# Second tower layer moved to split float32r products: hi/lo halves of the hidden activations and of W_top2, a reordered matmul loop, and retimed accumulate DMAs

A Trainium2 kernel in raw Bass, reviewed for correctness before it was run.

## The reference

~~~python
import numpy as np
import jax
import jax.numpy as jnp
def _softmax(x, axis=-1):
    return jax.nn.softmax(x, axis=axis)
def _gelu(x):
    return jax.nn.gelu(x, approximate=True)
def _silu(x):
    return jax.nn.silu(x)
def _sigmoid(x):
    return jax.nn.sigmoid(x)
def _layernorm(x, axis=-1, eps=1e-05):
    m = jnp.mean(x, axis=axis, keepdims=True)
    v = jnp.var(x, axis=axis, keepdims=True)
    return (x - m) / jnp.sqrt(v + eps)
def _scatter_add(tgt, idx, src, axis=0):
    return tgt.at[idx].add(src)
def _segment_sum(src, seg, n):
    return jax.ops.segment_sum(src, seg, n)
kernel_name = 'mk_dlrm_tower_d1_rec_r8_c82fa5'
def setup_inputs(seed: int=0):
    np.random.seed(seed)
    _w = jnp.asarray
    def _rec_inputs():
        import jax
        import jax.numpy as jnp
        _tk = jax.random.key(seed)
        dense_ctx = jax.random.normal(jax.random.fold_in(_tk, 190), (2048, 16), jnp.float32)
        ids = jnp.stack([jax.random.randint(jax.random.fold_in(_tk, 200 + f), (2048,), 0, v, jnp.int32) for f, v in enumerate([1000, 125000, 1250, 1250, 1250, 125000, 1000, 12500, 1250, 12500, 1000, 12500, 1000, 12500, 1000, 125000, 12500, 1000, 12500, 1250, 1250, 1250, 1000, 1000, 1000, 12500, 12500, 1000, 1250, 1000, 1250, 1000])], axis=1)
        tbl_0 = 0.05 * jax.random.normal(jax.random.fold_in(_tk, 500 + 0), (1000, 64), jnp.float32)
        tbl_1 = 0.05 * jax.random.normal(jax.random.fold_in(_tk, 500 + 1), (125000, 64), jnp.float32)
        tbl_2 = 0.05 * jax.random.normal(jax.random.fold_in(_tk, 500 + 2), (1250, 64), jnp.float32)
        tbl_3 = 0.05 * jax.random.normal(jax.random.fold_in(_tk, 500 + 3), (1250, 64), jnp.float32)
        tbl_4 = 0.05 * jax.random.normal(jax.random.fold_in(_tk, 500 + 4), (1250, 64), jnp.float32)
        tbl_5 = 0.05 * jax.random.normal(jax.random.fold_in(_tk, 500 + 5), (125000, 64), jnp.float32)
        tbl_6 = 0.05 * jax.random.normal(jax.random.fold_in(_tk, 500 + 6), (1000, 64), jnp.float32)
        tbl_7 = 0.05 * jax.random.normal(jax.random.fold_in(_tk, 500 + 7), (12500, 64), jnp.float32)
        tbl_8 = 0.05 * jax.random.normal(jax.random.fold_in(_tk, 500 + 8), (1250, 64), jnp.float32)
        tbl_9 = 0.05 * jax.random.normal(jax.random.fold_in(_tk, 500 + 9), (12500, 64), jnp.float32)
        tbl_10 = 0.05 * jax.random.normal(jax.random.fold_in(_tk, 500 + 10), (1000, 64), jnp.float32)
        tbl_11 = 0.05 * jax.random.normal(jax.random.fold_in(_tk, 500 + 11), (12500, 64), jnp.float32)
        tbl_12 = 0.05 * jax.random.normal(jax.random.fold_in(_tk, 500 + 12), (1000, 64), jnp.float32)
        tbl_13 = 0.05 * jax.random.normal(jax.random.fold_in(_tk, 500 + 13), (12500, 64), jnp.float32)
        tbl_14 = 0.05 * jax.random.normal(jax.random.fold_in(_tk, 500 + 14), (1000, 64), jnp.float32)
        tbl_15 = 0.05 * jax.random.normal(jax.random.fold_in(_tk, 500 + 15), (125000, 64), jnp.float32)
        tbl_16 = 0.05 * jax.random.normal(jax.random.fold_in(_tk, 500 + 16), (12500, 64), jnp.float32)
        tbl_17 = 0.05 * jax.random.normal(jax.random.fold_in(_tk, 500 + 17), (1000, 64), jnp.float32)
        tbl_18 = 0.05 * jax.random.normal(jax.random.fold_in(_tk, 500 + 18), (12500, 64), jnp.float32)
        tbl_19 = 0.05 * jax.random.normal(jax.random.fold_in(_tk, 500 + 19), (1250, 64), jnp.float32)
        tbl_20 = 0.05 * jax.random.normal(jax.random.fold_in(_tk, 500 + 20), (1250, 64), jnp.float32)
        tbl_21 = 0.05 * jax.random.normal(jax.random.fold_in(_tk, 500 + 21), (1250, 64), jnp.float32)
        tbl_22 = 0.05 * jax.random.normal(jax.random.fold_in(_tk, 500 + 22), (1000, 64), jnp.float32)
        tbl_23 = 0.05 * jax.random.normal(jax.random.fold_in(_tk, 500 + 23), (1000, 64), jnp.float32)
        tbl_24 = 0.05 * jax.random.normal(jax.random.fold_in(_tk, 500 + 24), (1000, 64), jnp.float32)
        tbl_25 = 0.05 * jax.random.normal(jax.random.fold_in(_tk, 500 + 25), (12500, 64), jnp.float32)
        tbl_26 = 0.05 * jax.random.normal(jax.random.fold_in(_tk, 500 + 26), (12500, 64), jnp.float32)
        tbl_27 = 0.05 * jax.random.normal(jax.random.fold_in(_tk, 500 + 27), (1000, 64), jnp.float32)
        tbl_28 = 0.05 * jax.random.normal(jax.random.fold_in(_tk, 500 + 28), (1250, 64), jnp.float32)
        tbl_29 = 0.05 * jax.random.normal(jax.random.fold_in(_tk, 500 + 29), (1000, 64), jnp.float32)
        tbl_30 = 0.05 * jax.random.normal(jax.random.fold_in(_tk, 500 + 30), (1250, 64), jnp.float32)
        tbl_31 = 0.05 * jax.random.normal(jax.random.fold_in(_tk, 500 + 31), (1000, 64), jnp.float32)
        _rk = jax.random.fold_in(_tk, 7)
        W_top1 = 0.0441942 * jax.random.normal(jax.random.fold_in(_tk, 801), (512, 512), jnp.float32)
        W_top2 = 0.0441942 * jax.random.normal(jax.random.fold_in(_tk, 802), (512, 256), jnp.float32)
        W_top3 = 0.0625 * jax.random.normal(jax.random.fold_in(_tk, 803), (256, 1), jnp.float32)
        b_top1 = jnp.zeros((512,), jnp.float32)
        b_top2 = jnp.zeros((256,), jnp.float32)
        return (dense_ctx, ids, tbl_0, tbl_1, tbl_2, tbl_3, tbl_4, tbl_5, tbl_6, tbl_7, tbl_8, tbl_9, tbl_10, tbl_11, tbl_12, tbl_13, tbl_14, tbl_15, tbl_16, tbl_17, tbl_18, tbl_19, tbl_20, tbl_21, tbl_22, tbl_23, tbl_24, tbl_25, tbl_26, tbl_27, tbl_28, tbl_29, tbl_30, tbl_31, W_top1, b_top1, W_top2, b_top2, W_top3)
    dense_ctx, ids, tbl_0, tbl_1, tbl_2, tbl_3, tbl_4, tbl_5, tbl_6, tbl_7, tbl_8, tbl_9, tbl_10, tbl_11, tbl_12, tbl_13, tbl_14, tbl_15, tbl_16, tbl_17, tbl_18, tbl_19, tbl_20, tbl_21, tbl_22, tbl_23, tbl_24, tbl_25, tbl_26, tbl_27, tbl_28, tbl_29, tbl_30, tbl_31, W_top1, b_top1, W_top2, b_top2, W_top3 = _rec_inputs()
    def _L0_rec_setup():
        import jax, jax.numpy as jnp
        import numpy as np
        NUM_FIELDS = 32
        BATCH = 2048
        EMBED_DIM = 64
        _pairs = np.array([(i, j) for i in range(NUM_FIELDS - 1) for j in range(i + 1, NUM_FIELDS)], dtype=np.int32)
        ROW = jnp.asarray(_pairs[:, 0])
        COL = jnp.asarray(_pairs[:, 1])
        key = jax.random.key(seed)
        x = jax.random.normal(key, (BATCH, NUM_FIELDS, EMBED_DIM), dtype=jnp.float32)
        return {'x': x}
    _L0_rec_all = _L0_rec_setup()
    _L0_rec_in = {k: v for k, v in _L0_rec_all.items() if k in ()}
    del _L0_rec_all
    return {'dense_ctx': dense_ctx, 'ids': ids, 'tbl_0': tbl_0, 'tbl_1': tbl_1, 'tbl_2': tbl_2, 'tbl_3': tbl_3, 'tbl_4': tbl_4, 'tbl_5': tbl_5, 'tbl_6': tbl_6, 'tbl_7': tbl_7, 'tbl_8': tbl_8, 'tbl_9': tbl_9, 'tbl_10': tbl_10, 'tbl_11': tbl_11, 'tbl_12': tbl_12, 'tbl_13': tbl_13, 'tbl_14': tbl_14, 'tbl_15': tbl_15, 'tbl_16': tbl_16, 'tbl_17': tbl_17, 'tbl_18': tbl_18, 'tbl_19': tbl_19, 'tbl_20': tbl_20, 'tbl_21': tbl_21, 'tbl_22': tbl_22, 'tbl_23': tbl_23, 'tbl_24': tbl_24, 'tbl_25': tbl_25, 'tbl_26': tbl_26, 'tbl_27': tbl_27, 'tbl_28': tbl_28, 'tbl_29': tbl_29, 'tbl_30': tbl_30, 'tbl_31': tbl_31, 'W_top1': W_top1, 'b_top1': b_top1, 'W_top2': W_top2, 'b_top2': b_top2, 'W_top3': W_top3}
def reference(dense_ctx, ids, tbl_0, tbl_1, tbl_2, tbl_3, tbl_4, tbl_5, tbl_6, tbl_7, tbl_8, tbl_9, tbl_10, tbl_11, tbl_12, tbl_13, tbl_14, tbl_15, tbl_16, tbl_17, tbl_18, tbl_19, tbl_20, tbl_21, tbl_22, tbl_23, tbl_24, tbl_25, tbl_26, tbl_27, tbl_28, tbl_29, tbl_30, tbl_31, W_top1, b_top1, W_top2, b_top2, W_top3):
    import jax
    import jax.numpy as jnp
    def _L0_rec_ref(x):
        import jax, jax.numpy as jnp
        import numpy as np
        NUM_FIELDS = 32
        BATCH = 2048
        EMBED_DIM = 64
        _pairs = np.array([(i, j) for i in range(NUM_FIELDS - 1) for j in range(i + 1, NUM_FIELDS)], dtype=np.int32)
        ROW = jnp.asarray(_pairs[:, 0])
        COL = jnp.asarray(_pairs[:, 1])
        s = jnp.sum(x, axis=-1)
        return s[:, ROW] * s[:, COL]
    e = jnp.stack([tbl_0[ids[:, 0]], tbl_1[ids[:, 1]], tbl_2[ids[:, 2]], tbl_3[ids[:, 3]], tbl_4[ids[:, 4]], tbl_5[ids[:, 5]], tbl_6[ids[:, 6]], tbl_7[ids[:, 7]], tbl_8[ids[:, 8]], tbl_9[ids[:, 9]], tbl_10[ids[:, 10]], tbl_11[ids[:, 11]], tbl_12[ids[:, 12]], tbl_13[ids[:, 13]], tbl_14[ids[:, 14]], tbl_15[ids[:, 15]], tbl_16[ids[:, 16]], tbl_17[ids[:, 17]], tbl_18[ids[:, 18]], tbl_19[ids[:, 19]], tbl_20[ids[:, 20]], tbl_21[ids[:, 21]], tbl_22[ids[:, 22]], tbl_23[ids[:, 23]], tbl_24[ids[:, 24]], tbl_25[ids[:, 25]], tbl_26[ids[:, 26]], tbl_27[ids[:, 27]], tbl_28[ids[:, 28]], tbl_29[ids[:, 29]], tbl_30[ids[:, 30]], tbl_31[ids[:, 31]]], axis=1)
    z = _L0_rec_ref(e)
    z = z.reshape(z.shape[0], -1)
    h = jnp.concatenate([z, dense_ctx], axis=1)
    h = jnp.maximum(h @ W_top1 + b_top1, 0.0)
    h = jnp.maximum(h @ W_top2 + b_top2, 0.0)
    y = h @ W_top3
    return y
_drawn_inputs = setup_inputs
def setup_inputs(seed=0):
    import zlib
    import numpy as np
    out = dict(_drawn_inputs(seed))
    spreads = {'b_top1': (0.0, 0.1), 'b_top2': (0.0, 0.1)}
    factors = {}
    for name, (base, spread) in spreads.items():
        noise = np.random.default_rng([zlib.crc32(name.encode()), seed]).standard_normal(out[name].shape)
        drawn = base * np.exp(spread * noise) if base else spread * noise
        out[name] = jnp.asarray(drawn.astype(out[name].dtype))
    for name, factor in factors.items():
        out[name] = (out[name] * factor).astype(out[name].dtype)
    return out
~~~

## The kernel before

This version passed the check below.

~~~python
from contextlib import ExitStack
import concourse.bass as bass
from concourse import mybir
P = 128
BATCH = 2048
FIELDS = 32
EMBED = 64
DENSE = 16
PAIRS = FIELDS * (FIELDS - 1) // 2
H1 = 512
H2 = 256
TILES = BATCH // P
K1 = (PAIRS + DENSE) // P
K2 = H1 // P
K3 = H2 // P
HALF = FIELDS // 2
RING = HALF - 1
VOCAB = [1000, 125000, 1250, 1250, 1250, 125000, 1000, 12500, 1250, 12500, 1000, 12500, 1000, 12500, 1000, 125000,
         12500, 1000, 12500, 1250, 1250, 1250, 1000, 1000, 1000, 12500, 12500, 1000, 1250, 1000, 1250, 1000]
SLOTS = [f for v in (1000, 1250, 12500, 125000) for f in range(FIELDS) if VOCAB[f] == v]
CHUNK_TILES = [2, 2, 3, 3, 3, 3]
CHUNK_SELECTED = [0, 0, 2, 4, 5, 5]
CHUNKS = len(CHUNK_TILES)
FIRST_TILE = [sum(CHUNK_TILES[:c]) for c in range(CHUNKS)]
CT = max(CHUNK_TILES)
CHUNK = CT * P
A_SLOTS = VOCAB.count(1000)
B_SLOTS = VOCAB.count(1250)
SMALL = A_SLOTS + B_SLOTS
MIDDLE = VOCAB.count(12500)
M_SEL = max(CHUNK_SELECTED)
A_GROUPS = A_SLOTS // 2
B_GROUPS = (B_SLOTS + 1) // 2
S_GROUPS = A_GROUPS + B_GROUPS
SEL_SLOTS = SMALL + M_SEL
LA, LB, LM = 16, 20, 98
A_COLS = A_GROUPS * LA
B_COLS = B_GROUPS * LB
S_COLS = A_COLS + B_COLS
V_SMALL = 2 * S_COLS
RS_COLS = S_COLS + M_SEL * LM
SHIFT = 17
MULTIPLIER = {LA: 16384, LB: 13108, LM: 2675}
for _length, _rows in ((LA, 1000), (LB, 1250), (LM, 12500)):
    assert (_rows >> 1) * MULTIPLIER[_length] < 1 << 24
    assert all(((r >> 1) * MULTIPLIER[_length]) >> SHIFT == r // _length for r in range(_rows))
HALF_ROW = EMBED // 2
BLOCKS = [("a", j * A_COLS // 2, A_COLS // 2) for j in range(2)]
BLOCKS += [("b", A_COLS + at, n) for at, n in ((0, 2 * B_COLS // 5), (2 * B_COLS // 5, 2 * B_COLS // 5),
                                               (4 * B_COLS // 5, B_COLS - 4 * B_COLS // 5))]
A_BLOCKS = 2
SMALL_BLOCKS = len(BLOCKS)
BLOCKS += [("m", S_COLS + m * LM, LM) for m in range(M_SEL)]
BLOCK_SLOTS = 4
BLOCK_VALUES = max(n * (HALF_ROW if kind == "m" else EMBED) for kind, _, n in BLOCKS)
ADD_AFTER = [39, 44, 56, 62, 72]
MIDDLE_SUMS = [(2, "before small picks", 0, 1), (2, "after small picks", 1, 2), (2, "before pairs", 2, 3), (3, "before small picks", 3, 4), (4, "before small picks", 4, 5)]
LOAD_AFTER_GATHERS = 1
CCE_VALUES = 2048
BY_HALF = (list(range(A_GROUPS)) + list(range(A_SLOTS, A_SLOTS + B_GROUPS))
           + list(range(A_GROUPS, A_SLOTS)) + list(range(A_SLOTS + B_GROUPS, SMALL)) + [None]
           + list(range(SMALL, SEL_SLOTS)))
W2_AT = 0
W3_AT = W2_AT + K2 * H2
B1_AT = W3_AT + K3
B2_AT = B1_AT + K2
ID_AT = B2_AT + K3
WEIGHT_COLS = ID_AT + P
GATHER_BUFFERS = 3
GATHERED = [CHUNK_TILES[c] * (FIELDS - SMALL - CHUNK_SELECTED[c]) for c in range(CHUNKS)]
GATHER_ROWS = [max(GATHERED[s::GATHER_BUFFERS]) for s in range(GATHER_BUFFERS)]
BANK = 512
BANKS = 3
BANK_ORDER = [(layer, c, m) for c in range(CHUNKS) for layer, n in (("l1", K2), ("l2", K3)) for m in range(n)]
BANK_USE = {use: n for n, use in enumerate(BANK_ORDER)}
def _small(c):
    return [("small", c, t) for t in range(CHUNK_TILES[c])]
def _middle(c):
    return [("middle", c, t) for t in range(CHUNK_TILES[c] if CHUNK_SELECTED[c] else 0)]
CANDIDATE_ORDER = [use for c in range(CHUNKS) for use in _small(c) + _middle(c)]
CANDIDATE_USE = {use: n for n, use in enumerate(CANDIDATE_ORDER)}
SMALL_SPLIT_STEPS = 2 * 2 * (3 + 2)
MIDDLE_SPLIT_STEPS = 3 + 2
def _middle_splits(c):
    return sum(m0 < CHUNK_SELECTED[c] for _, _, m0, _ in MIDDLE_SUMS)
def pair_order():
    return [(i, (i + d) % FIELDS) for d in range(1, HALF) for i in range(FIELDS)] + [
        (i, i + HALF) for i in range(HALF)]
def build_program(nc, ids, ids_by_slot, dense, w1, weights, multipliers, rows_a, rows_b, rows_m, tables, hi_dram, out):
    f32 = mybir.dt.float32
    f32r = mybir.dt.float32r
    bf16 = mybir.dt.bfloat16
    i32 = mybir.dt.int32
    ALU = mybir.AluOpType
    ACT = mybir.ActivationFunctionType
    AX = mybir.AxisListType
    with ExitStack() as stack:
        hold = stack.enter_context
        ids_sb = hold(nc.sbuf_tensor([P, TILES, FIELDS], i32))
        hi_int = hold(nc.sbuf_tensor([P, TILES, SEL_SLOTS], i32))
        lo = hold(nc.sbuf_tensor([P, TILES, SEL_SLOTS], f32))
        lo_small = hold(nc.sbuf_tensor([P, TILES, A_SLOTS + 2 * B_GROUPS], bf16))
        hi_by_slot = hold(nc.sbuf_tensor([len(BY_HALF), BATCH], bf16))
        multiplier = hold(nc.sbuf_tensor([len(BY_HALF), 1], f32))
        blocks = hold(nc.sbuf_tensor([P, BLOCK_SLOTS, BLOCK_VALUES], f32))
        row_sums = hold(nc.sbuf_tensor([P, RS_COLS], f32))
        rest = hold(nc.sbuf_tensor([P, RS_COLS], f32))
        small_parts = hold(nc.sbuf_tensor([P, 3, V_SMALL], bf16))
        middle_parts = hold(nc.sbuf_tensor([P, 3, M_SEL * LM], bf16))
        small_hot = hold(nc.sbuf_tensor([P, 2, S_GROUPS, CHUNK], bf16))
        middle_hot = hold(nc.sbuf_tensor([P, 2, M_SEL, CHUNK], bf16))
        lo_hot = hold(nc.sbuf_tensor([P, CT, V_SMALL], bf16))
        picked = hold(nc.sbuf_tensor([P, CT, V_SMALL], f32))
        picked_middle = hold(nc.sbuf_tensor([P, 2, M_SEL, LM], bf16))
        lane64 = hold(nc.sbuf_tensor([P, 1], f32))
        lane128 = hold(nc.sbuf_tensor([P, 1], f32))
        count_small = hold(nc.sbuf_tensor([P, V_SMALL], bf16))
        count_middle = hold(nc.sbuf_tensor([P, LM], f32))
        gathered = hold(nc.sbuf_tensor([P, sum(GATHER_ROWS), EMBED], f32))
        sums = hold(nc.sbuf_tensor([P, 2, CT, FIELDS + HALF], f32))
        dense_sb = hold(nc.sbuf_tensor([P, TILES, DENSE], f32))
        w_sb = hold(nc.sbuf_tensor([P, WEIGHT_COLS], f32))
        w1_hi = hold(nc.sbuf_tensor([P, K1, H1], f32r))
        w1_lo = hold(nc.sbuf_tensor([P, K1, H1], f32r))
        z = hold(nc.sbuf_tensor([P, 2, CT, PAIRS + DENSE], f32))
        zt_hi = hold(nc.sbuf_tensor([P, K1, CHUNK], f32r))
        zt_lo = hold(nc.sbuf_tensor([P, K1, CHUNK], f32r))
        hidden = hold(nc.sbuf_tensor([P, K2 + K3, CHUNK], f32))
        y_sb = hold(nc.sbuf_tensor([1, BATCH], f32))
        zt_ps = hold(nc.psum_tensor([P, 2, BANK], f32))
        bank_ps = hold(nc.psum_tensor([P, BANKS, BANK], f32))
        cand_ps = hold(nc.psum_tensor([P, 2, BANK], f32))
        y_ps = hold(nc.psum_tensor([1, BANK], f32))
        ids_loaded = hold(nc.semaphore("ids_loaded"))
        ids_by_slot_loaded = hold(nc.semaphore("ids_by_slot_loaded"))
        multipliers_loaded = hold(nc.semaphore("multipliers_loaded"))
        hi_stored = hold(nc.semaphore("hi_stored"))
        dense_loaded = hold(nc.semaphore("dense_loaded"))
        w1_loaded = hold(nc.semaphore("w1_loaded"))
        weights_loaded = hold(nc.semaphore("weights_loaded"))
        block_loaded = [hold(nc.semaphore(f"block_loaded_{s}")) for s in range(BLOCK_SLOTS)]
        block_added = [hold(nc.semaphore(f"block_added_{s}")) for s in range(BLOCK_SLOTS)]
        block_summed = hold(nc.semaphore("block_summed"))
        hi_spread = [hold(nc.semaphore(f"hi_spread_{s}")) for s in range(2)]
        constants_ready = hold(nc.semaphore("constants_ready"))
        parts_cleared = hold(nc.semaphore("parts_cleared"))
        hi_steps = hold(nc.semaphore("hi_steps"))
        lo_steps = hold(nc.semaphore("lo_steps"))
        hi_ready = hold(nc.semaphore("hi_ready"))
        split_steps = hold(nc.semaphore("split_steps"))
        hot_ready = hold(nc.semaphore("hot_ready"))
        lo_hot_ready = hold(nc.semaphore("lo_hot_ready"))
        candidates_ready = hold(nc.semaphore("candidates_ready"))
        candidates_read = hold(nc.semaphore("candidates_read"))
        rows_gathered = [hold(nc.semaphore(f"rows_gathered_{c}")) for c in range(CHUNKS)]
        small_summed = hold(nc.semaphore("small_summed"))
        rows_summed = hold(nc.semaphore("rows_summed"))
        sums_extended = hold(nc.semaphore("sums_extended"))
        w1_hi_ready = hold(nc.semaphore("w1_hi_ready"))
        w1_lo_ready = hold(nc.semaphore("w1_lo_ready"))
        z_ready = hold(nc.semaphore("z_ready"))
        dense_placed = hold(nc.semaphore("dense_placed"))
        z_transposed = hold(nc.semaphore("z_transposed"))
        zt_hi_ready = hold(nc.semaphore("zt_hi_ready"))
        zt_lo_ready = hold(nc.semaphore("zt_lo_ready"))
        bank_filled = hold(nc.semaphore("bank_filled"))
        bank_read = hold(nc.semaphore("bank_read"))
        y_filled = hold(nc.semaphore("y_filled"))
        y_read = hold(nc.semaphore("y_read"))
        y_stored = hold(nc.semaphore("y_stored"))
        block = hold(nc.Block())
        w2 = w_sb[:, W2_AT:W3_AT].rearrange("p (k m) -> p k m", k=K2)
        w3 = w_sb[:, W3_AT:B1_AT]
        b1 = w_sb[:, B1_AT:B2_AT]
        b2 = w_sb[:, B2_AT:ID_AT]
        identity = w_sb[:, ID_AT:ID_AT + P]
        slot_ids = z[0:len(BY_HALF)].rearrange("p b t k -> p (b t k)").bitcast(i32)
        w1_whole = hidden[:].rearrange("p k n -> p (k n)")[:, 0:K1 * H1]
        h1, h2 = hidden[:, 0:K2], hidden[:, K2:K2 + K3]
        def gathered_rows(c):
            first = sum(GATHER_ROWS[:c % GATHER_BUFFERS])
            return gathered[:, first:first + GATHERED[c], :].rearrange("p (t s) e -> p t s e", t=CHUNK_TILES[c])
        def additions(n):
            return sum(BLOCKS[x][0] == "m" for x in range(n % BLOCK_SLOTS, n + 1, BLOCK_SLOTS))
        @block.sync
        def _(sp):
            def load_block(n):
                kind, first, cols = BLOCKS[n]
                if n >= BLOCK_SLOTS:
                    sp.wait_ge(block_summed, n - BLOCK_SLOTS + 1)
                if kind == "m":
                    source = rows_m[n - SMALL_BLOCKS][0]
                else:
                    rows, at = (rows_a, first) if kind == "a" else (rows_b, first - A_COLS)
                    source = rows[:, at * EMBED:(at + cols) * EMBED]
                sp.dma_start(blocks[:, n % BLOCK_SLOTS, 0:source.shape[1]],
                             source).then_inc(block_loaded[n % BLOCK_SLOTS], 16)
            sp.dma_start(slot_ids[:, 0:BATCH], ids_by_slot).then_inc(ids_by_slot_loaded, 16)
            sp.wait_ge(ids_loaded, 16)
            for n in range(SMALL_BLOCKS):
                load_block(n)
            sp.dma_start(w1_whole, w1).then_inc(w1_loaded, 16)
            sp.wait_ge(hi_spread[0], 32)
            sp.dma_start(w_sb[:], weights).then_inc(weights_loaded, 16)
            sp.dma_start(dense_sb[:], dense).then_inc(dense_loaded, 16)
            for n in range(SMALL_BLOCKS, len(BLOCKS)):
                if n == SMALL_BLOCKS + LOAD_AFTER_GATHERS:
                    sp.wait_ge(rows_gathered[0], 16 * GATHERED[0])
                if n >= SMALL_BLOCKS + 2:
                    sp.wait_ge(block_added[(n - 2) % BLOCK_SLOTS], 16 * additions(n - 2))
                load_block(n)
            sp.wait_ge(y_read, CHUNKS)
            sp.dma_start(out.rearrange("b o -> o b"), y_sb[:]).then_inc(y_stored, 16)
            sp.wait_ge(y_stored, 16)
        @block.gpsimd
        def _(pool):
            def add_second_halves(n):
                values = BLOCKS[n][2] * HALF_ROW
                pool.wait_ge(block_loaded[n % BLOCK_SLOTS], 16 * (n // BLOCK_SLOTS + 1))
                pool.dma_start(blocks[:, n % BLOCK_SLOTS, 0:values], rows_m[n - SMALL_BLOCKS][1], accum_op=ALU.add,
                               max_dma_last_dim=4 * CCE_VALUES).then_inc(block_added[n % BLOCK_SLOTS], 16)
            for h in range(2):
                nc.gpsimd.iota(lane64[h * 64:h * 64 + 64, :], [[0, 1]], 0, 1,
                               allow_small_or_imprecise_dtypes=True).then_inc(constants_ready, 1)
            pool.wait_ge(constants_ready, 2)
            nc.gpsimd.iota(lane128[:], [[0, 1]], 0, 1, allow_small_or_imprecise_dtypes=True).then_inc(constants_ready, 1)
            nc.gpsimd.iota(count_small[:, 0:2 * A_COLS], [[1, LA], [0, 2 * A_GROUPS]], 0, 0,
                           allow_small_or_imprecise_dtypes=True).then_inc(constants_ready, 1)
            nc.gpsimd.iota(count_small[:, 2 * A_COLS:], [[1, LB], [0, 2 * B_GROUPS]], 0, 0,
                           allow_small_or_imprecise_dtypes=True).then_inc(constants_ready, 1)
            nc.gpsimd.iota(count_middle[:], [[1, LM]], 0, 0,
                           allow_small_or_imprecise_dtypes=True).then_inc(constants_ready, 1)
            pool.wait_ge(ids_loaded, 16)
            started = 0
            for c in range(CHUNKS):
                rows = gathered_rows(c)
                if c >= GATHER_BUFFERS:
                    pool.wait_ge(rows_summed, c - GATHER_BUFFERS + 1)
                for t in range(CHUNK_TILES[c]):
                    for n, slot in enumerate(range(SMALL + CHUNK_SELECTED[c], FIELDS)):
                        if started in ADD_AFTER:
                            add_second_halves(SMALL_BLOCKS + ADD_AFTER.index(started))
                        started += 1
                        pool.indirect_dma_start(
                            rows[:, t, n, :], None, tables[slot],
                            bass.IndirectOffsetOnAxis(ap=ids_sb[:, FIRST_TILE[c] + t, slot:slot + 1], axis=0),
                        ).then_inc(rows_gathered[c], 16)
        @block.vector
        def _(dve):
            def sum_block(n):
                kind, at, cols = BLOCKS[n]
                row = HALF_ROW if kind == "m" else EMBED
                if kind == "m":
                    dve.wait_ge(block_added[n % BLOCK_SLOTS], 16 * additions(n))
                else:
                    dve.wait_ge(block_loaded[n % BLOCK_SLOTS], 16 * (n // BLOCK_SLOTS + 1))
                nc.vector.tensor_reduce(row_sums[:, at:at + cols],
                                        blocks[:, n % BLOCK_SLOTS, 0:cols * row].rearrange("p (c e) -> p c e", e=row),
                                        axis=AX.X, op=ALU.add).then_inc(block_summed, 1)
            def split(regions, parts, step):
                for r in range(3):
                    source = row_sums if r == 0 else rest
                    for p0, p1, src, dst, n in regions:
                        nc.vector.tensor_copy(parts[p0:p1, r, dst:dst + n],
                                              source[p0:p1, src:src + n]).then_inc(split_steps, 1)
                    step += len(regions)
                    dve.wait_ge(split_steps, step)
                    if r < 2:
                        for p0, p1, src, dst, n in regions:
                            nc.vector.tensor_tensor(rest[p0:p1, src:src + n], source[p0:p1, src:src + n],
                                                    parts[p0:p1, r, dst:dst + n],
                                                    op=ALU.subtract).then_inc(split_steps, 1)
                        step += len(regions)
                        dve.wait_ge(split_steps, step)
                return step
            def make_lo_hot(c):
                nt, t0 = CHUNK_TILES[c], FIRST_TILE[c]
                for at, first, slots, length in ((0, 0, A_SLOTS, LA), (2 * A_COLS, A_SLOTS, 2 * B_GROUPS, LB)):
                    end = at + slots * length
                    nc.vector.tensor_tensor(
                        lo_hot[:, 0:nt, at:end].rearrange("p t (l f) -> p t l f", l=length),
                        count_small[:, None, at:end].to_broadcast([P, nt, end - at]).rearrange(
                            "p t (l f) -> p t l f", l=length),
                        lo_small[:, t0:t0 + nt, None, first:first + slots].to_broadcast([P, nt, length, slots]),
                        op=ALU.is_equal).then_inc(lo_hot_ready, 1)
            def make_hot(c):
                n = CHUNK_TILES[c] * P
                dve.wait_ge(hi_spread[c % 2], 16 * sum(2 + (CHUNK_SELECTED[x] > 0) for x in range(c % 2, c + 1, 2)))
                hot = small_hot[:, c % 2, :, 0:n]
                nc.vector.tensor_scalar(hot, hot, lane64[:], None, op0=ALU.is_equal).then_inc(hot_ready, 1)
                if CHUNK_SELECTED[c]:
                    hot = middle_hot[:, c % 2, 0:CHUNK_SELECTED[c], 0:n]
                    nc.vector.tensor_scalar(hot, hot, lane128[:], None, op0=ALU.is_equal).then_inc(hot_ready, 1)
            def sum_middle_tables(chunk, place, step):
                for at_chunk, at_place, m0, m1 in MIDDLE_SUMS:
                    if (at_chunk, at_place) == (chunk, place):
                        for m in range(m0, m1):
                            sum_block(SMALL_BLOCKS + m)
                        dve.wait_ge(block_summed, SMALL_BLOCKS + m1)
                        step = split([(0, P, S_COLS + m0 * LM, m0 * LM, (m1 - m0) * LM)], middle_parts, step)
                return step
            def pick_small(c):
                nt = CHUNK_TILES[c]
                s = sums[:, c % 2]
                dve.wait_ge(lo_hot_ready, 2 * c + 2)
                for t in range(nt):
                    n = CANDIDATE_USE["small", c, t]
                    dve.wait_ge(candidates_ready, n + 1)
                    nc.vector.tensor_tensor(picked[:, t], lo_hot[:, t], cand_ps[:, n % 2, 0:V_SMALL],
                                            op=ALU.mult).then_inc(candidates_read, 1)
                dve.wait_ge(candidates_read, CANDIDATE_USE["small", c, nt - 1] + 1)
                nc.vector.tensor_reduce(
                    s[:, 0:nt, 0:A_SLOTS],
                    picked[:, 0:nt, 0:2 * A_COLS].rearrange("p t (l f) -> p t f l", l=LA), axis=AX.X, op=ALU.add
                ).then_inc(small_summed, 1)
                nc.vector.tensor_reduce(
                    s[:, 0:nt, A_SLOTS:SMALL],
                    picked[:, 0:nt, 2 * A_COLS:].rearrange("p t (l f) -> p t f l", l=LB)[:, :, 0:B_SLOTS, :],
                    axis=AX.X, op=ALU.add).then_inc(small_summed, 1)
            def pick_middle(c):
                for t in range(CHUNK_TILES[c] if CHUNK_SELECTED[c] else 0):
                    n = CANDIDATE_USE["middle", c, t]
                    dve.wait_ge(candidates_read, n - 1)
                    dve.wait_ge(candidates_ready, n + 1)
                    for m in range(CHUNK_SELECTED[c]):
                        slot = SMALL + m
                        last = nc.vector.scalar_tensor_tensor(
                            picked_middle[:, n % 2, m], count_middle[:], lo[:, FIRST_TILE[c] + t, slot:slot + 1],
                            cand_ps[:, n % 2, m * LM:(m + 1) * LM], op0=ALU.is_equal, op1=ALU.mult,
                            accum_out=sums[:, c % 2, t, slot:slot + 1])
                    last.then_inc(candidates_read, 1)
            def multiply_pairs(c):
                nt = CHUNK_TILES[c]
                s = sums[:, c % 2, 0:nt]
                first_gathered = SMALL + CHUNK_SELECTED[c]
                dve.wait_ge(rows_gathered[c], 16 * nt * (FIELDS - first_gathered))
                nc.vector.tensor_reduce(s[:, :, first_gathered:FIELDS], gathered_rows(c), axis=AX.X,
                                        op=ALU.add).then_inc(rows_summed, 1)
                dve.wait_ge(small_summed, 2 * c + 2)
                nc.vector.tensor_copy(s[:, :, FIELDS:FIELDS + HALF], s[:, :, 0:HALF]).then_inc(sums_extended, 1)
                dve.wait_ge(rows_summed, c + 1)
                if CHUNK_SELECTED[c]:
                    dve.wait_ge(candidates_read, CANDIDATE_USE["middle", c, nt - 1] + 1)
                dve.wait_ge(sums_extended, c + 1)
                if c >= 2:
                    dve.wait_ge(z_transposed, K1 * (c - 1))
                row = s.ap[0]
                pitch = FIELDS + HALF
                first = bass.AP(tensor=s.tensor, offset=s.offset, ap=[list(row), [pitch, nt], [0, RING], [1, FIELDS]])
                second = bass.AP(tensor=s.tensor, offset=s.offset + 1,
                                 ap=[list(row), [pitch, nt], [1, RING], [1, FIELDS]])
                nc.vector.tensor_tensor(
                    z[:, c % 2, 0:nt, 0:RING * FIELDS].rearrange("p t (d i) -> p t d i", d=RING),
                    first, second, op=ALU.mult).then_inc(z_ready, 1)
                nc.vector.tensor_tensor(z[:, c % 2, 0:nt, RING * FIELDS:PAIRS], s[:, :, 0:HALF], s[:, :, HALF:FIELDS],
                                        op=ALU.mult).then_inc(z_ready, 1)
            def split_z(c):
                cols = CHUNK_TILES[c] * P
                for k in range(K1):
                    n = c * K1 + k
                    dve.wait_ge(zt_hi_ready, n + 1)
                    nc.vector.tensor_tensor(zt_lo[:, k, 0:cols], zt_ps[:, n % 2, 0:cols],
                                            zt_hi[:, k, 0:cols].bitcast(f32), op=ALU.subtract).then_inc(zt_lo_ready, 1)
            nc.vector.memset(small_parts[:], 0.0).then_inc(parts_cleared, 1)
            dve.wait_ge(ids_by_slot_loaded, 16)
            halves = slot_ids[:, 0:BATCH]
            nc.vector.tensor_scalar(halves, halves, 1, None, op0=ALU.logical_shift_right).then_inc(hi_steps, 1)
            dve.wait_ge(hi_steps, 1)
            dve.wait_ge(multipliers_loaded, 16)
            nc.vector.tensor_scalar(halves, halves, multiplier[:], None, op0=ALU.mult).then_inc(hi_steps, 1)
            dve.wait_ge(hi_steps, 2)
            nc.vector.tensor_scalar(halves, halves, SHIFT, None, op0=ALU.logical_shift_right).then_inc(hi_steps, 1)
            dve.wait_ge(hi_steps, 3)
            nc.vector.tensor_copy(hi_by_slot[:], halves).then_inc(hi_ready, 1)
            dve.wait_ge(ids_loaded, 16)
            nc.vector.tensor_scalar(hi_int[:], ids_sb[:, :, 0:SEL_SLOTS], 1, None,
                                    op0=ALU.logical_shift_right).then_inc(lo_steps, 1)
            dve.wait_ge(lo_steps, 1)
            classes = ((0, A_SLOTS, LA), (A_SLOTS, SMALL, LB), (SMALL, SEL_SLOTS, LM))
            for s0, s1, length in classes:
                nc.vector.tensor_scalar(hi_int[:, :, s0:s1], hi_int[:, :, s0:s1], float(MULTIPLIER[length]), None,
                                        op0=ALU.mult).then_inc(lo_steps, 1)
            dve.wait_ge(lo_steps, 4)
            nc.vector.tensor_scalar(hi_int[:], hi_int[:], SHIFT, None, op0=ALU.logical_shift_right).then_inc(lo_steps, 1)
            dve.wait_ge(lo_steps, 5)
            for s0, s1, length in classes:
                nc.vector.scalar_tensor_tensor(lo[:, :, s0:s1], hi_int[:, :, s0:s1], float(-length),
                                               ids_sb[:, :, s0:s1], op0=ALU.mult, op1=ALU.add).then_inc(lo_steps, 1)
            dve.wait_ge(lo_steps, 8)
            nc.vector.tensor_copy(lo_small[:], lo[:, :, 0:A_SLOTS + 2 * B_GROUPS]).then_inc(lo_steps, 1)
            dve.wait_ge(lo_steps, 9)
            dve.wait_ge(constants_ready, 6)
            make_lo_hot(0)
            dve.wait_ge(parts_cleared, 1)
            step = 0
            for first, end, src, dst, n in ((0, A_BLOCKS, 0, 0, A_COLS), (A_BLOCKS, SMALL_BLOCKS, A_COLS, 2 * A_COLS, B_COLS)):
                for m in range(first, end):
                    sum_block(m)
                dve.wait_ge(block_summed, end)
                step = split([(h * 64, h * 64 + 64, src, dst + h * n, n) for h in range(2)], small_parts, step)
            make_hot(0)
            for c in range(CHUNKS):
                step = sum_middle_tables(c, "before small picks", step)
                pick_small(c)
                step = sum_middle_tables(c, "after small picks", step)
                if c + 1 < CHUNKS:
                    make_lo_hot(c + 1)
                    make_hot(c + 1)
                pick_middle(c)
                step = sum_middle_tables(c, "before pairs", step)
                multiply_pairs(c)
                if c == 0:
                    dve.wait_ge(w1_hi_ready, 1)
                    nc.vector.tensor_tensor(w1_lo[:].rearrange("p k m -> p (k m)"), w1_whole,
                                            w1_hi[:].rearrange("p k m -> p (k m)").bitcast(f32),
                                            op=ALU.subtract).then_inc(w1_lo_ready, 1)
                split_z(c)
        @block.scalar
        def _(act):
            def spread_hi(c):
                first, n = FIRST_TILE[c] * P, CHUNK_TILES[c] * P
                if c >= 2:
                    act.wait_ge(candidates_ready, CANDIDATE_USE[_small(c - 2)[-1]] + 1)
                    if CHUNK_SELECTED[c - 2]:
                        act.wait_ge(candidates_ready, CANDIDATE_USE[_middle(c - 2)[-1]] + 1)
                for h in range(2):
                    source = hi_dram[None, h * S_GROUPS:(h + 1) * S_GROUPS, first:first + n]
                    act.dma_start(small_hot[h * 64:h * 64 + 64, c % 2, :, 0:n],
                                  source.to_broadcast([64, S_GROUPS, n])).then_inc(hi_spread[c % 2], 16)
                if CHUNK_SELECTED[c]:
                    source = hi_dram[None, 2 * S_GROUPS:2 * S_GROUPS + CHUNK_SELECTED[c], first:first + n]
                    act.dma_start(middle_hot[:, c % 2, 0:CHUNK_SELECTED[c], 0:n],
                                  source.to_broadcast([P, CHUNK_SELECTED[c], n])).then_inc(hi_spread[c % 2], 16)
            def place_dense(c):
                nt, t0 = CHUNK_TILES[c], FIRST_TILE[c]
                if c >= 2:
                    act.wait_ge(z_transposed, K1 * (c - 1))
                nc.scalar.copy(z[:, c % 2, 0:nt, PAIRS:], dense_sb[:, t0:t0 + nt, :]).then_inc(dense_placed, 1)
            def read_outputs(c):
                first, n = FIRST_TILE[c] * P, CHUNK_TILES[c] * P
                act.wait_ge(y_filled, c + 1)
                nc.scalar.copy(y_sb[:, first:first + n], y_ps[:, 0:n]).then_inc(y_read, 1)
            def run_chunk(c):
                cols = CHUNK_TILES[c] * P
                for k in range(K1):
                    n = c * K1 + k
                    act.wait_ge(z_transposed, n + 1)
                    nc.scalar.copy(zt_hi[:, k, 0:cols], zt_ps[:, n % 2, 0:cols]).then_inc(zt_hi_ready, 1)
                if c + 1 < CHUNKS:
                    place_dense(c + 1)
                if c:
                    read_outputs(c - 1)
                if c + 2 < CHUNKS:
                    spread_hi(c + 2)
                for m in range(K2):
                    n = BANK_USE["l1", c, m]
                    act.wait_ge(bank_filled, n + 1)
                    nc.scalar.activation(h1[:, m, 0:cols], bank_ps[:, n % BANKS, 0:cols], ACT.Relu,
                                         bias=b1[:, m:m + 1]).then_inc(bank_read, 1)
                for m in range(K3):
                    n = BANK_USE["l2", c, m]
                    act.wait_ge(bank_filled, n + 1)
                    nc.scalar.activation(h2[:, m, 0:cols], bank_ps[:, n % BANKS, 0:cols], ACT.Relu,
                                         bias=b2[:, m:m + 1]).then_inc(bank_read, 1)
            act.dma_start(multiplier[:], multipliers).then_inc(multipliers_loaded, 16)
            act.dma_start(ids_sb[:], ids).then_inc(ids_loaded, 16)
            act.wait_ge(hi_ready, 1)
            act.dma_start(hi_dram, hi_by_slot[:]).then_inc(hi_stored, 16)
            act.wait_ge(hi_stored, 16)
            spread_hi(0)
            act.wait_ge(w1_loaded, 16)
            spread_hi(1)
            nc.scalar.copy(w1_hi[:].rearrange("p k m -> p (k m)"), w1_whole).then_inc(w1_hi_ready, 1)
            act.wait_ge(dense_loaded, 16)
            act.wait_ge(hi_ready, 1)
            act.wait_ge(weights_loaded, 16)
            act.wait_ge(w1_lo_ready, 1)
            place_dense(0)
            for c in range(CHUNKS):
                run_chunk(c)
            read_outputs(CHUNKS - 1)
        @block.tensor
        def _(pe):
            def take_bank(n):
                if n >= BANKS:
                    pe.wait_ge(bank_read, n - BANKS + 1)
                return bank_ps[:, n % BANKS]
            def select(use):
                kind, c, t = use
                n = CANDIDATE_USE[use]
                if n >= 2:
                    pe.wait_ge(candidates_read, n - 1)
                made = sum(1 + (CHUNK_SELECTED[x] > 0) for x in range(c)) + (1 if kind == "small" else 2)
                pe.wait_ge(hot_ready, made)
                pe.wait_ge(split_steps, SMALL_SPLIT_STEPS + (MIDDLE_SPLIT_STEPS * _middle_splits(c) if kind == "middle" else 0))
                bank = cand_ps[:, n % 2]
                lanes = slice(t * P, (t + 1) * P)
                if kind == "small":
                    for g in range(S_GROUPS):
                        if g < A_GROUPS:
                            at, pitch, length, n_groups, first = 0, A_COLS, LA, A_GROUPS, g
                        else:
                            at, pitch, length, n_groups, first = 2 * A_COLS, B_COLS, LB, B_GROUPS, g - A_GROUPS
                        to = bank[:, at:at + 2 * pitch].rearrange("p (l h g) -> p g h l", h=2, g=n_groups)[:, first]
                        for r in range(3):
                            by = small_parts[:, r, at:at + 2 * pitch].rearrange("p (h c) -> p h c", h=2)[
                                :, :, first * length:(first + 1) * length]
                            last = nc.tensor.matmul(to, small_hot[:, c % 2, g, lanes], by, start=r == 0, stop=r == 2)
                else:
                    for m in range(CHUNK_SELECTED[c]):
                        for r in range(3):
                            last = nc.tensor.matmul(bank[:, m * LM:(m + 1) * LM], middle_hot[:, c % 2, m, lanes],
                                                    middle_parts[:, r, m * LM:(m + 1) * LM], start=r == 0, stop=r == 2)
                last.then_inc(candidates_ready, 1)
            def layer3(c):
                n = CHUNK_TILES[c] * P
                if c:
                    pe.wait_ge(y_read, c)
                for k in range(K3):
                    pe.wait_ge(bank_read, BANK_USE["l2", c, k] + 1)
                    last = nc.tensor.matmul(y_ps[:, 0:n], w3[:, k:k + 1], h2[:, k, 0:n], start=k == 0, stop=k == K3 - 1)
                last.then_inc(y_filled, 1)
            def run_chunk(c):
                nt = CHUNK_TILES[c]
                cols = nt * P
                between = _small(c + 1) + _middle(c + 1) if c + 1 < CHUNKS else []
                steps = K2 + 1
                def fill(step):
                    first, end = ((len(between) * s + steps // 2) // steps for s in (step, step + 1))
                    for use in between[first:end]:
                        select(use)
                pe.wait_ge(z_ready, 2 * c + 2)
                pe.wait_ge(dense_placed, c + 1)
                for k in range(K1):
                    n = c * K1 + k
                    if n >= 2:
                        pe.wait_ge(zt_lo_ready, n - 1)
                    for t in range(nt):
                        last = nc.tensor.transpose(zt_ps[:, n % 2, t * P:(t + 1) * P],
                                                   z[:, c % 2, t, k * P:(k + 1) * P], identity)
                    last.then_inc(z_transposed, 1)
                    if k == 1 and c:
                        layer3(c - 1)
                fill(0)
                if c == 0:
                    pe.wait_ge(w1_lo_ready, 1)
                for m in range(K2):
                    bank = take_bank(BANK_USE["l1", c, m])[:, 0:cols]
                    for k in range(K1):
                        if m == 0:
                            pe.wait_ge(zt_lo_ready, c * K1 + k + 1)
                        w_hi, w_lo = (w[:, k, m * P:(m + 1) * P] for w in (w1_hi, w1_lo))
                        z_hi, z_lo = zt_hi[:, k, 0:cols], zt_lo[:, k, 0:cols]
                        nc.tensor.matmul(bank, w_hi, z_hi, start=k == 0, stop=False)
                        nc.tensor.matmul(bank, w_hi, z_lo, start=False, stop=False)
                        last = nc.tensor.matmul(bank, w_lo, z_hi, start=False, stop=k == K1 - 1)
                    last.then_inc(bank_filled, 1)
                    fill(m + 1)
                for m in range(K3):
                    bank = take_bank(BANK_USE["l2", c, m])[:, 0:cols]
                    for k in range(K2):
                        pe.wait_ge(bank_read, BANK_USE["l1", c, k] + 1)
                        last = nc.tensor.matmul(bank, w2[:, k, m * P:(m + 1) * P], h1[:, k, 0:cols],
                                                start=k == 0, stop=k == K2 - 1)
                    last.then_inc(bank_filled, 1)
            for use in _small(0) + _middle(0):
                select(use)
            pe.wait_ge(weights_loaded, 16)
            for c in range(CHUNKS):
                run_chunk(c)
            layer3(CHUNKS - 1)
def kernel(**inputs):
    import numpy as _np
    import concourse.bacc as _bacc
    from concourse import mybir as _mybir
    from concourse.bass_utils import run_bass_kernel_spmd as _run
    nc = _bacc.Bacc("TRN2", target_bir_lowering=False, num_devices=1)
    arrays = {}
    def put(name, a):
        arrays[name] = a = _np.ascontiguousarray(a)
        return nc.dram_tensor(name, a.shape, _mybir.dt.from_np(a.dtype), kind="ExternalInput").ap()
    tables = [_np.asarray(inputs[f"tbl_{f}"]) for f in SLOTS]
    def streamed(slots, halves, lanes, length):
        groups = len(slots) // halves
        a = _np.zeros((halves, groups, lanes * length, EMBED), _np.float32)
        for n, slot in enumerate(slots):
            if slot is not None:
                a[n // groups, n % groups, :len(tables[slot])] = tables[slot]
        a = a.reshape(halves, groups, lanes, length, EMBED).transpose(0, 2, 1, 3, 4)
        return a.reshape(halves * lanes, groups * length, EMBED)
    def by_half_rows(a):
        return a.reshape(P, -1, 2, HALF_ROW).transpose(2, 0, 1, 3).reshape(2, P, -1)
    row_of = {}
    for i in range(FIELDS - 1):
        for j in range(i + 1, FIELDS):
            row_of[i, j] = row_of[j, i] = len(row_of) // 2
    order = [row_of[SLOTS[i], SLOTS[j]] for i, j in pair_order()] + list(range(PAIRS, PAIRS + DENSE))
    def by_tile(a):
        return a.reshape(TILES, P, -1).transpose(1, 0, 2)
    def by_partition(w):
        w = _np.asarray(w).reshape(-1, P, w.shape[-1] if w.ndim > 1 else 1)
        return w.transpose(1, 0, 2).reshape(P, -1)
    weights = _np.concatenate(
        [by_partition(inputs[n]) for n in ("W_top2", "W_top3", "b_top1", "b_top2")]
        + [_np.eye(P, dtype=_np.float32)], axis=1)
    multipliers = _np.zeros((len(BY_HALF), 1), _np.float32)
    for n, slot in enumerate(BY_HALF):
        if slot is not None:
            multipliers[n, 0] = MULTIPLIER[LA if slot < A_SLOTS else LB if slot < SMALL else LM]
    ids = _np.asarray(inputs["ids"])[:, SLOTS]
    by_slot = _np.zeros((len(BY_HALF), TILES, P), ids.dtype)
    for n, slot in enumerate(BY_HALF):
        if slot is not None:
            by_slot[n] = ids[:, slot].reshape(TILES, P)
    gathered_tables = [put(f"table_{s}", tables[s]) if s >= SMALL + min(CHUNK_SELECTED) else None
                       for s in range(FIELDS)]
    build_program(
        nc, put("ids", by_tile(ids)), put("ids_by_slot", by_slot.reshape(-1, BATCH)),
        put("dense_ctx", by_tile(_np.asarray(inputs["dense_ctx"]))),
        put("w1", by_partition(_np.asarray(inputs["W_top1"])[order])), put("weights", weights),
        put("multipliers", multipliers),
        put("rows_a", streamed(list(range(A_SLOTS)), 2, 64, LA).reshape(P, -1)),
        put("rows_b", streamed(list(range(A_SLOTS, SMALL)) + [None], 2, 64, LB).reshape(P, -1)),
        [put(f"rows_m{m}", by_half_rows(streamed([SMALL + m], 1, P, LM))) for m in range(M_SEL)],
        gathered_tables,
        nc.dram_tensor("hi_by_slot", (len(BY_HALF), BATCH), _mybir.dt.bfloat16, kind="Internal").ap(),
        nc.dram_tensor("out", (BATCH, 1), _mybir.dt.float32, kind="ExternalOutput").ap())
    r = _run(nc, [arrays], core_ids=[0])
    return r.results[0]["out"]
~~~

## The change

The second layer multiplied `h1` by `w2` in plain fp32. This version gives it the form that layer 1 already has: each operand is split into a rounded float32r part and a float32r remainder, and three float32r products (hi·hi, hi·lo, lo·hi) are accumulated. ScalarE rounds `h1` into `h1_hi` as each bank is evacuated, and VectorE forms `h1_lo` in gaps of the next chunk's picking work. TensorE runs the layer with k outermost over two open banks, so it can start as soon as the first quarter of the hidden vector is split. The accumulate DMAs for the middle tables are moved later among the gathers to suit the new schedule.

~~~diff
--- before.py
+++ after.py
@@ -52,9 +52,9 @@
 SMALL_BLOCKS = len(BLOCKS)
 BLOCKS += [("m", S_COLS + m * LM, LM) for m in range(M_SEL)]
 BLOCK_SLOTS = 4
 BLOCK_VALUES = max(n * (HALF_ROW if kind == "m" else EMBED) for kind, _, n in BLOCKS)
-ADD_AFTER = [39, 44, 56, 62, 72]
+ADD_AFTER = [39, 44, 59, 66, 80]
 MIDDLE_SUMS = [(2, "before small picks", 0, 1), (2, "after small picks", 1, 2), (2, "before pairs", 2, 3), (3, "before small picks", 3, 4), (4, "before small picks", 4, 5)]
 LOAD_AFTER_GATHERS = 1
 CCE_VALUES = 2048
 BY_HALF = (list(range(A_GROUPS)) + list(range(A_SLOTS, A_SLOTS + B_GROUPS))
@@ -125,8 +125,12 @@
         z = hold(nc.sbuf_tensor([P, 2, CT, PAIRS + DENSE], f32))
         zt_hi = hold(nc.sbuf_tensor([P, K1, CHUNK], f32r))
         zt_lo = hold(nc.sbuf_tensor([P, K1, CHUNK], f32r))
         hidden = hold(nc.sbuf_tensor([P, K2 + K3, CHUNK], f32))
+        h1_hi = hold(nc.sbuf_tensor([P, K2, CHUNK], f32r))
+        h1_lo = hold(nc.sbuf_tensor([P, K2, CHUNK], f32r))
+        w2_hi = hold(nc.sbuf_tensor([P, K2, H2], f32r))
+        w2_lo = hold(nc.sbuf_tensor([P, K2, H2], f32r))
         y_sb = hold(nc.sbuf_tensor([1, BATCH], f32))
         zt_ps = hold(nc.psum_tensor([P, 2, BANK], f32))
         bank_ps = hold(nc.psum_tensor([P, BANKS, BANK], f32))
         cand_ps = hold(nc.psum_tensor([P, 2, BANK], f32))
@@ -156,8 +160,12 @@
         small_summed = hold(nc.semaphore("small_summed"))
         rows_summed = hold(nc.semaphore("rows_summed"))
         sums_extended = hold(nc.semaphore("sums_extended"))
         w1_hi_ready = hold(nc.semaphore("w1_hi_ready"))
+        w2_hi_ready = hold(nc.semaphore("w2_hi_ready"))
+        w2_lo_ready = hold(nc.semaphore("w2_lo_ready"))
+        h1_hi_ready = hold(nc.semaphore("h1_hi_ready"))
+        h1_lo_ready = hold(nc.semaphore("h1_lo_ready"))
         w1_lo_ready = hold(nc.semaphore("w1_lo_ready"))
         z_ready = hold(nc.semaphore("z_ready"))
         dense_placed = hold(nc.semaphore("dense_placed"))
         z_transposed = hold(nc.semaphore("z_transposed"))
@@ -353,8 +361,16 @@
                     z[:, c % 2, 0:nt, 0:RING * FIELDS].rearrange("p t (d i) -> p t d i", d=RING),
                     first, second, op=ALU.mult).then_inc(z_ready, 1)
                 nc.vector.tensor_tensor(z[:, c % 2, 0:nt, RING * FIELDS:PAIRS], s[:, :, 0:HALF], s[:, :, HALF:FIELDS],
                                         op=ALU.mult).then_inc(z_ready, 1)
+            def split_h1(c, m0, m1):
+                cols = CHUNK_TILES[c] * P
+                for m in range(m0, m1):
+                    dve.wait_ge(h1_hi_ready, c * K2 + m + 1)
+                    if c:
+                        dve.wait_ge(bank_filled, BANK_USE["l2", c - 1, K3 - 1] + 1)
+                    nc.vector.tensor_tensor(h1_lo[:, m, 0:cols], h1[:, m, 0:cols], h1_hi[:, m, 0:cols].bitcast(f32),
+                                            op=ALU.subtract).then_inc(h1_lo_ready, 1)
             def split_z(c):
                 cols = CHUNK_TILES[c] * P
                 for k in range(K1):
                     n = c * K1 + k
@@ -405,17 +421,26 @@
                 step = sum_middle_tables(c, "after small picks", step)
                 if c + 1 < CHUNKS:
                     make_lo_hot(c + 1)
                     make_hot(c + 1)
+                if c:
+                    split_h1(c - 1, 0, 2)
                 pick_middle(c)
+                if c:
+                    split_h1(c - 1, 2, K2)
                 step = sum_middle_tables(c, "before pairs", step)
                 multiply_pairs(c)
                 if c == 0:
                     dve.wait_ge(w1_hi_ready, 1)
                     nc.vector.tensor_tensor(w1_lo[:].rearrange("p k m -> p (k m)"), w1_whole,
                                             w1_hi[:].rearrange("p k m -> p (k m)").bitcast(f32),
                                             op=ALU.subtract).then_inc(w1_lo_ready, 1)
                 split_z(c)
+                if c == 0:
+                    dve.wait_ge(w2_hi_ready, 1)
+                    nc.vector.tensor_tensor(w2_lo[:], w2, w2_hi[:].bitcast(f32),
+                                            op=ALU.subtract).then_inc(w2_lo_ready, 1)
+            split_h1(CHUNKS - 1, 0, K2)
         @block.scalar
         def _(act):
             def spread_hi(c):
                 first, n = FIRST_TILE[c] * P, CHUNK_TILES[c] * P
@@ -456,8 +481,10 @@
                     n = BANK_USE["l1", c, m]
                     act.wait_ge(bank_filled, n + 1)
                     nc.scalar.activation(h1[:, m, 0:cols], bank_ps[:, n % BANKS, 0:cols], ACT.Relu,
                                          bias=b1[:, m:m + 1]).then_inc(bank_read, 1)
+                    act.wait_ge(bank_read, n + 1)
+                    nc.scalar.copy(h1_hi[:, m, 0:cols], h1[:, m, 0:cols]).then_inc(h1_hi_ready, 1)
                 for m in range(K3):
                     n = BANK_USE["l2", c, m]
                     act.wait_ge(bank_filled, n + 1)
                     nc.scalar.activation(h2[:, m, 0:cols], bank_ps[:, n % BANKS, 0:cols], ACT.Relu,
@@ -473,8 +500,9 @@
             nc.scalar.copy(w1_hi[:].rearrange("p k m -> p (k m)"), w1_whole).then_inc(w1_hi_ready, 1)
             act.wait_ge(dense_loaded, 16)
             act.wait_ge(hi_ready, 1)
             act.wait_ge(weights_loaded, 16)
+            nc.scalar.copy(w2_hi[:], w2).then_inc(w2_hi_ready, 1)
             act.wait_ge(w1_lo_ready, 1)
             place_dense(0)
             for c in range(CHUNKS):
                 run_chunk(c)
@@ -555,15 +583,21 @@
                         nc.tensor.matmul(bank, w_hi, z_lo, start=False, stop=False)
                         last = nc.tensor.matmul(bank, w_lo, z_hi, start=False, stop=k == K1 - 1)
                     last.then_inc(bank_filled, 1)
                     fill(m + 1)
-                for m in range(K3):
-                    bank = take_bank(BANK_USE["l2", c, m])[:, 0:cols]
-                    for k in range(K2):
-                        pe.wait_ge(bank_read, BANK_USE["l1", c, k] + 1)
-                        last = nc.tensor.matmul(bank, w2[:, k, m * P:(m + 1) * P], h1[:, k, 0:cols],
-                                                start=k == 0, stop=k == K2 - 1)
-                    last.then_inc(bank_filled, 1)
+                banks = [take_bank(BANK_USE["l2", c, m])[:, 0:cols] for m in range(K3)]
+                if c == 0:
+                    pe.wait_ge(w2_lo_ready, 1)
+                for k in range(K2):
+                    pe.wait_ge(h1_lo_ready, c * K2 + k + 1)
+                    h_hi, h_lo = h1_hi[:, k, 0:cols], h1_lo[:, k, 0:cols]
+                    for m in range(K3):
+                        w_hi, w_lo = (w[:, k, m * P:(m + 1) * P] for w in (w2_hi, w2_lo))
+                        nc.tensor.matmul(banks[m], w_hi, h_hi, start=k == 0, stop=False)
+                        nc.tensor.matmul(banks[m], w_hi, h_lo, start=False, stop=False)
+                        last = nc.tensor.matmul(banks[m], w_lo, h_hi, start=False, stop=k == K2 - 1)
+                        if k == K2 - 1:
+                            last.then_inc(bank_filled, 1)
             for use in _small(0) + _middle(0):
                 select(use)
             pe.wait_ge(weights_loaded, 16)
             for c in range(CHUNKS):
~~~

## The check

The check is the build for the chip, then a run in the instruction-level simulator with its race detector on. The run must end, and the outputs must be finite and agree with the reference within bounds. The ways it can end:

A. it passes
B. a data race: two accesses to the same memory (SBUF, PSUM or DRAM) that nothing orders, a PSUM bank conflict among them
C. a semaphore race: a wait that different increments can meet, or an increment or clear that is not ordered with a wait and can change what the wait sees
D. deadlock or hang: instructions wait on each other for ever, whether the build finds the cycle, the simulator stops, or the run times out
E. NaN or inf turns up in an output or on the way
F. wrong values: finite, but they differ from the reference by more than the check allows
G. a read of memory that was never written or still holds another tile's data, or an access out of bounds
H. the build refuses the kernel: no space, an operand or instruction that the hardware rules do not allow, or a check of the builder such as low-precision accumulation
I. the chip stops the program with an error

## The review, before the run

**SBUF space (least trusted).** The new tensors add 6144 + 6144 + 4096 + 4096 = 20480 bytes per partition. The old tensors sum to 189272: `blocks` 50176, `gathered` 71·256 = 18176, `small_hot` 16896, `z` 12288, `hidden` 9216, `w1_hi` and `w1_lo` 16384, `zt_hi` and `zt_lo` 12288, `y_sb` 8192, and smaller ones. The total is 209752, plus about 200 for 32-byte rounding. The Trainium skill's SBUF page gives about 208 KiB usable on trn2, which is 212992. It fits with roughly 3 KB over. PSUM is unchanged at 2+3+2+1 = 8 banks, and semaphores go from 49 to 53.

**h1.** ScalarE writes it, then waits on its own increment (`act.wait_ge(bank_read, n + 1)`) before the copy reads it. Only ScalarE increments `bank_read`, so the value is exact. VectorE reads after `h1_hi_ready >= c*K2+m+1`. The next overwrite waits on `bank_filled` of l1 (c+1, m). TensorE reaches that only after l2 of chunk c, which waited for all four `h1_lo_ready` steps, so VectorE's reads are ordered.

**h1_hi.** Its readers are VectorE (same chain) and l2 on TensorE. ScalarE has already waited for both l2 banks of chunk c before it starts l1 of c+1. Safe.

**h1_lo.** `split_h1(c)` waits `bank_filled >= BANK_USE["l2", c-1, K3-1] + 1` = 6c, the last matmul of the earlier l2. Safe.

**w2_hi, w2_lo.** The weights DMA reaches ScalarE by `weights_loaded` and VectorE by `w2_hi_ready`, and TensorE gets `w2_hi` and `w2_lo` by `w2_lo_ready`. This is the transitive pattern already used for `w1`.

**Two open PSUM groups.** l2 uses n = 6c+4 and 6c+5, which are banks 1 and 2. `take_bank` waits for `bank_read` of 6c+2 and 6c+3, so l1 m=1 and m=2 have been evacuated. The groups are in separate banks, so one `start` cannot clear the other's written bits. l1 m=3 is in bank 0. `bank_filled` still rises m=0 then m=1, on each bank's last matmul. The removed l1 `bank_read` waits are covered by the `h1_lo_ready` chain.

**Deadlock between VectorE and TensorE.** With six selects the fills are: small0; small1; small2 and middle0; middle1; middle2.
- `split_h1(c-1, 0, 2)` precedes `pick_middle(c)` and needs only l1 m=0 and m=1, which precede fill(2).
- fill(4) selects middle2 and needs middle0 read. VectorE gets there without m=2 or m=3.
- `split_h1(c-1, 2, K2)` follows all middle picks, and the last select comes before l2. No cycle.
- ScalarE's new copies wait on nothing from VectorE, so l1 m=3 gets its bank.
- `make_hot(c+1)` needs `spread_hi(c+1)`, issued by ScalarE in chunk c-1 before its l1 reads.
- In chunk 0 the `w2_hi` copy precedes ScalarE's wait on `w1_lo_ready`.
- The last chunk is split after the loop. `h1_lo_ready` totals 24, the last value awaited.

**ADD_AFTER.** Gathers per chunk are 22, 22, 27, 21, 18, 18. Positions 59 and 66 fall in chunk 2, and 80 in chunk 3, as did 56, 62 and 72. Block 9 needs `block_summed >= 6` (VectorE entering chunk 2) and block 7 added (position 59), neither of which needs chunk 3 gathers. Block 8 needs block 6 added at 44. Each sum's add is issued in time: m=2 in chunk 2, m=3 by chunk 3, m=4 by chunk 4.

**Shapes, dtypes, uninitialised reads.** All float32r operands are written as float32r by ScalarE or VectorE. Columns are 0:256 or 0:384 on both write and read. `w2` is [P,4,256], matching `w2_hi`. The SBUF inputs of VectorE's new instructions all start at partition 0.

**Numerics.** Only the lo·lo product is dropped, as layer 1 already does and passes.

Chances: A 88%, B 3%, C 1%, D 3%, E 0.5%, F 1%, G 0.5%, H 2.5%, I 0.5%.

Forecast: A.

## The result

The version passed the check.

## Which parts matter

Each of these was run through the same check:

- the change without its part at lines 477 to 565 (from `act.wait_ge(w1_lo_ready, 1)`) of the kernel before: deadlocked ("DeadlockException: Deadlock detected! / simulate(): machine quiescent with 12 timeline(s) still parked — deadlock: /   core 0 I-1047: parked on SemWait { wait: SyncWait { sync_type: semaphore, id: 145, ant_name: Some("z_transposed"), wait_mode: sem_ge_imm, wait_value: Some(5), wait_reg: None }, receive_overhead_ns: 8 }")

## Why

The run with a part left out shows how tightly the new pieces are tied. Without the part at lines 477 to 565 the kernel has neither `nc.scalar.copy(w2_hi[:], w2).then_inc(w2_hi_ready, 1)` nor the new TensorE loop. VectorE keeps `dve.wait_ge(w2_hi_ready, 1)`, which stands after `split_z(0)`, and nothing raises that semaphore any more. In code order, all of VectorE's trip 1 lies behind this wait.

The printed waiter fits. K1 is 4, and ScalarE's `act.wait_ge(z_transposed, n + 1)` asks for 5 only at chunk 1, k = 0, after it has finished chunk 0. The transposes it needs are TensorE's first in `run_chunk(1)`, behind `pe.wait_ge(z_ready, 2 * c + 2)`, which is 4. Those increments come from `multiply_pairs(1)`, beyond VectorE's parked wait. So ScalarE waits for TensorE, TensorE for VectorE, and VectorE for a copy that no longer exists. Only the ScalarE wait is printed; the other two links are read from the code.

**Split work between chunks.** In trip c VectorE splits `h1` of chunk c-1 before `multiply_pairs(c)` and `split_z(c)`. TensorE's layer 2 of chunk c-1 precedes its transposes of chunk c. Had the splits stood after `split_z(c)`, VectorE would wait for transposes that TensorE reaches only after `h1_lo_ready`. The split of all four parts before `pick_small(c)` would also lock for a chunk with six selects: fill(2) selects small2, which needs small0 read, and l1 m=2 comes after fill(2). The code asks for m = 0 and 1 only after `pick_small(c)`. The last chunk has its own `split_h1(CHUNKS - 1, 0, K2)`, so `h1_lo_ready` reaches 24. These slips were not run.

**Reads and overwrites.** ScalarE reads `h1` back only after `act.wait_ge(bank_read, n + 1)`, and ScalarE alone raises `bank_read`. It overwrites `h1` and `h1_hi` in chunk c+1 only after l1 banks that TensorE fills after layer 2 of chunk c, which consumed all four splits. `h1_lo` is rewritten after `bank_filled` reaches 6c, the end of the previous layer 2. In chunk 0, `hidden` still stages W_top1; `act.wait_ge(w1_lo_ready, 1)` precedes every write to `h1`.

**Two open sums.** Uses 6c+4 and 6c+5 fall in banks 1 and 2. `take_bank` waits for `bank_read` of 6c+2 and 6c+3, so l1 m=1 and m=2 have left those banks. The Trainium skill's PSUM page says that a starting matmul clears the written bits of its whole bank over the quadrants it writes. With k outermost, two groups in one bank would therefore have lost a partial sum. Separate banks avoid that (not run).

**Accumulate DMAs.** Gathers per chunk are 22, 22, 27, 21, 18, 18. Positions 59 and 66 stay in chunk 2 and 80 in chunk 3, the same chunks as 56, 62 and 72. The middle table due before pairs in chunk 2 is added at 59, and the one due in chunk 4 at 80.

**Space.** The tensors come to 209752 bytes per partition before padding, and the build took them.

The evidence does not settle the size of the numerical error, nor any ordering in the layer-2 loop taken singly, since the only partial run did not contain that loop.

## On a chip

The pass does not show how the chip rounds when it writes float32r or multiplies it, and the hi/lo split of `h1` and `w2` depends on that; nothing shown measures it. The orderings rest on semaphore waits and on each engine's program order in the code, not on simulated timing.

## The review in hindsight

The forecast was right. The deciding step was the trace of VectorE against TensorE. The review listed the fills for six selects, placed each `split_h1` among them, and found that no split waits for a matmul behind a select that VectorE has yet to release. It also singled out that "In chunk 0 the `w2_hi` copy precedes ScalarE's wait on `w1_lo_ready`". The run without that copy, which also lacked the new layer-2 loop, deadlocked, so the copy itself is needed; its place ahead of that wait was not tested.

The space count held: the old tensors do sum to 189272 bytes and the new ones add 20480. Naming space as the least trusted place was reasonable with about 3 KB to spare.

One small gap: the review treats `h1` as a plain buffer and does not say that `hidden` first holds W_top1 through `w1_whole`. The unchanged `act.wait_ge(w1_lo_ready, 1)` covers it, but a full account of `h1` should close it.

## What to carry to other kernels

When a change adds a split step between two engines, write out each engine's code order for one trip, and check that no new wait stands ahead of work that its own producer needs. Match every new wait to an increment that survives and to its total, the trip after the loop included; the run above without the `w2_hi` copy stopped with a printed wait on a different semaphore, so trace such a message back engine by engine. When a reordered matmul loop holds two sums open, check that they lie in different banks or quadrants, since the PSUM page says that a starting matmul clears written bits over the whole bank for the quadrants it writes.
